# A change to a kernel

A Trainium2 kernel in raw Bass. Each change is traced through the code before it is run; then its result is given, and at the end why.

## The inputs

The reference program's inputs, by name, type and shape:

~~~text
x: float32 [50000, 256]
src: int32 [12500]
dst: int32 [12500]
edge_attr_64: float32 [12500, 64]
edge_weight: float32 [12500]
node_type_100: int32 [50000]
L0_gnn_W_qkv: float32 [768, 256]
L0_gnn_b_qkv: float32 [768]
L0_gnn_W_ff: float32 [256, 256]
L0_gnn_b_ff: float32 [256]
L1_gnn_embed_table: float32 [100, 256]
L1_gnn_W_dist: float32 [64, 256]
L1_gnn_b_dist: float32 [256]
L1_gnn_W_comb: float32 [512, 256]
L1_gnn_b_comb: float32 [256]
~~~

## The kernel

This version passes the check below. Parts that the changes do not touch are left out, as marked.

~~~python
from contextlib import ExitStack
import concourse.bass as bass
from concourse import mybir
import numpy as np
P = 128
ALU = mybir.AluOpType
ACT = mybir.ActivationFunctionType
AX = mybir.AxisListType
F32 = mybir.dt.float32
BF16 = mybir.dt.bfloat16
I32 = mybir.dt.int32
EPS = 1e-5
FAR = 1.0e30
SKIP = float(1 << 20)
CUTOFF = 5.0
def after(eng, sem, count):
    if not (isinstance(count, int) and count < 1):
        eng.wait_ge(sem, count)
def back(h, par, k, unroll=2):
    return h + (par - k) // unroll, (par - k) % unroll
def build(nc, x, src, dst, attr, weight, ntype, w_qkv, b_qkv, w_ff, b_ff, table, w_dist, b_dist, w_comb, b_comb, out):
    N, D = x.shape
    E, RBF = attr.shape
    SPECIES = table.shape[0]
    DC = D // P
    HD = 32
    HPC = P // HD
    SCALE = float(1.0 / np.sqrt(HD))
    ROWS = 4
    STEP = P * ROWS
    SLOTS = 4
    G = -(-N // STEP)
    REST = N - (G - 1) * STEP
    REST_J = 3
    REST_P = REST // REST_J
    assert REST_P * REST_J == REST and REST_P % 16 == 0 and REST_P <= P and G % 2 == 0
    EB = 2 * P
    B = -(-E // EB)
    T = 2 * B
    FULL_T, REST_E = divmod(E, P)
    CHUNKS = 10
    CHUNK = E // CHUNKS
# ... lines 43 to 45 left out
    def sb(name, shape, dt=F32):
        return ctx.enter_context(nc.sbuf_tensor(name, shape, dt))
    def sem(name):
        return ctx.enter_context(nc.semaphore(name))
    def sems(name):
        return [sem(f"{name}{i}") for i in range(2)]
    ps = ctx.enter_context(nc.psum_tensor("ps", [P, 8, 512], F32))
    def bank(k):
        return ps[:, k, :].rearrange("p (c n) -> p c n", c=2)
    ident = sb("ident", [P, P])
# ... lines 56 to 60 left out
    one_col = sb("one_col", [P, 1])
# ... lines 62 to 64 left out
    wc = sb("wc", [P, 2 * DC, D])
    wc_mean = sb("wc_mean", [P, 2 * DC])
    w_mix = sb("w_mix", [P, DC, D])
    bc = sb("bc", [P, D])
    bc_mean = sb("bc_mean", [P, 1])
    bff_row = sb("bff_row", [P, D])
    bff_col = sb("bff_col", [P, DC])
    bqkv = sb("bqkv", [P, 3 * DC])
    w_raw = sb("w_raw", [P, 3 * DC + DC, D])
    wT = sb("wT", [P, DC, 4 * D])
# ... lines 75 to 86 left out
    tyf = sb("tyf", [P, T])
    ty_rows = sb("ty_rows", [T, P])
    ty_idx = sb("ty_idx", [P, SLOTS, 1], I32)
    ty = sb("ty", [P, SLOTS, 1], I32)
    xin = sb("xin", [P, SLOTS, ROWS * D])
# ... lines 92 to 98 left out
    pairs_i, pairs_gt, descents = (early.enter_context(nc.sbuf_tensor(*a)) for a in (
        ("pairs_i", [T, 2, P], I32), ("pairs_gt", [T, P], F32), ("descents", [T, 1], F32)))
    dst_chunk, place, less, tied, early_tied = (early.enter_context(nc.sbuf_tensor(n, [P, CHUNK], dt)) for n, dt in (
        ("dst_chunk", I32), ("place", F32), ("less", F32), ("tied", F32), ("early_tied", F32)))
    s_dst, s_src, edge_i, rank_i = (early.enter_context(nc.sbuf_tensor(n, [P, T], I32)) for n in ("s_dst", "s_src", "edge_i", "rank_i"))
    s_wgt, dst_f, edge_f, rank = (early.enter_context(nc.sbuf_tensor(n, [P, T], F32)) for n in ("s_wgt", "dst_f", "edge_f", "rank"))
    part = early.enter_context(nc.sbuf_tensor("part", [P, 1], F32))
    m_rank, m_src, m_dst = (early.enter_context(nc.sbuf_tensor(n, [P, 1], I32)) for n in ("m_rank", "m_src", "m_dst"))
    m_wgt = early.enter_context(nc.sbuf_tensor("m_wgt", [P, 1], F32))
    m_attr = early.enter_context(nc.sbuf_tensor("m_attr", [P, RBF], F32))
# ... lines 109 to 114 left out
    on = sb("on", [P, SLOTS, ROWS * D])
# ... lines 116 to 155 left out
    s_w = sem("weights_landed")
# ... lines 157 to 160 left out
    s_id = sem("ident_ready")
    s_wchain = sem("weight_arithmetic")
    s_cm = sem("column_mean_ready")
    s_wready = sem("mix_weights_ready")
    s_wtp = sem("weight_transposed")
    s_wtc = sem("weight_copied")
# ... lines 167 to 172 left out
    s_hs = sem("constants_cleared")
    s_wsum = sem("weight_sums")
# ... lines 175 to 180 left out
    o_desc = sem("descents_counted")
    o_sum = sem("descents_summed")
# ... lines 183 to 198 left out
    n_x = [sem(f"node_rows_landed{i}") for i in range(SLOTS)]
# ... lines 200 to 202 left out
    n_tf = sem("type_float")
    n_z = sem("node_z_ready")
    n_tp = sem("node_z_transposed")
    n_tc = sem("node_zT_copied")
# ... lines 207 to 220 left out
    s_w1 = sem("node_weights_landed")
# ... lines 222 to 227 left out
    s_tyt = sem("types_transposed")
    s_tyc = sem("types_copied")
# ... lines 230 to 279 left out
    src_o = nc.dram_tensor("src_o", [E], I32).ap()
    dst_o = nc.dram_tensor("dst_o", [E], I32).ap()
    weight_o = nc.dram_tensor("weight_o", [E], F32).ap()
    attr_o = nc.dram_tensor("attr_o", [E, RBF], F32).ap()
    type_rows = nc.dram_tensor("type_rows", [T * P], F32).ap()
    block = ctx.enter_context(nc.Block())
    x_steps = x[0:(G - 1) * STEP, :].rearrange("(g p j) d -> g p (j d)", p=P, j=ROWS)
# ... lines 287 to 290 left out
    ntype_rows = ntype.rearrange("(n a) -> n a", a=1)
    def inside(g):
        return not isinstance(g, int) or 0 <= g < G
    def size(g):
        return (REST_P, REST_J) if isinstance(g, int) and g == G - 1 else (P, ROWS)
    def node_steps(eng, node, first=0):
        for g in range(first, 2 * SLOTS):
            node(*divmod(g, SLOTS))
        H = (G - 3) // SLOTS
        with eng.Fori(2, H) as h:
            for q in range(SLOTS):
                node(h, q)
        for g in range(SLOTS * H, G):
            node(*divmod(g, SLOTS))
    def within(b):
        return not isinstance(b, int) or 0 <= b < B
    def upto(b):
        return min(b, B) if isinstance(b, int) else b
    def edge_turns(eng, edge):
        for b in range(4):
            edge(*divmod(b, 2))
        with eng.Fori(2, B // 2) as h:
            for par in range(2):
                edge(h, par)
        for b in range(B // 2 * 2, B + 3):
            edge(*divmod(b, 2))
    def own(eng, passed):
        eng.sem_inc(passed, 1)
    @block.sync
    def _(sp):
        with nc.allow_non_contiguous_dma(reason="bias columns, once"):
            sp.dma_start(wc[:], w_comb.rearrange("(c p) n -> p c n", p=P)).then_inc(s_w1, 16)
            sp.dma_start(bc[:], b_comb.rearrange("(a n) -> a n", a=1).to_broadcast([P, D])).then_inc(s_w1, 16)
            sp.dma_start(bff_row[:], b_ff.rearrange("(a n) -> a n", a=1).to_broadcast([P, D])).then_inc(s_w1, 16)
            for g in range(SLOTS):
                sp.dma_start(xin[:, g, :], x_steps[g]).then_inc(n_x[g], 16)
            sp.wait_ge(s_pad, 1)
            for k, a in enumerate((dst, dst[1:E])):
                n = a.shape[0]
                full = n // P
                sp.dma_start(pairs_i[0:full, k, :], a[0:full * P].rearrange("(t p) -> t p", p=P)).then_inc(o_rows, 16)
                sp.dma_start(pairs_i[full:full + 1, k, 0:n - full * P],
                             a[full * P:n].rearrange("(t p) -> t p", t=1)).then_inc(o_rows, 16)
            for to, a in ((src_o, src), (dst_o, dst), (weight_o, weight)):
                sp.dma_start(to.rearrange("(a n) -> a n", n=CHUNK // 2), a.rearrange("(a n) -> a n", n=CHUNK // 2)).then_inc(o_copied, 16)
            sp.dma_start(w_raw[:, 0:3 * DC, :], w_qkv.rearrange("(c p) n -> p c n", p=P)).then_inc(s_w, 16)
            sp.dma_start(w_raw[:, 3 * DC:, :], w_ff.rearrange("(c p) n -> p c n", p=P)).then_inc(s_w, 16)
            sp.dma_start(bff_col[:], b_ff.rearrange("(c p) -> p c", p=P)).then_inc(s_w, 16)
            sp.dma_start(bqkv[:], b_qkv.rearrange("(c p) -> p c", p=P)).then_inc(s_w, 16)
            sp.dma_start(wd[0:RBF, :], w_dist).then_inc(s_w, 16)
            sp.dma_start(wd[RBF:RBF + 1, :], b_dist.rearrange("(a n) -> a n", a=1)).then_inc(s_w, 16)
            sp.dma_start(tab[:], table).then_inc(s_w, 16)
            sp.dma_start(attr_o, attr).then_inc(o_attr, 16)
            sp.wait_ge(o_done, 1)
            for k, a in enumerate((src_o, dst_o, dst_o[1:E])):
                n = a.shape[0]
                full = n // P
                sp.dma_start(rows_i[0:full, k, :], a[0:full * P].rearrange("(t p) -> t p", p=P)).then_inc(s_rows, 16)
                sp.dma_start(rows_i[full:full + 1, k, 0:n - full * P],
                             a[full * P:n].rearrange("(t p) -> t p", t=1)).then_inc(s_rows, 16)
# ... lines 351 to 353 left out
        def load(h, q):
            g = SLOTS * h + q
            sp.wait_ge(n_z, g - SLOTS + 1)
            own(sp, s_sp_passed)
            sp.wait_ge(n_tp, 2 * (g - SLOTS + 1))
            if size(g) == (P, ROWS):
                sp.dma_start(xin[:, q, :], x_steps[g]).then_inc(n_x[q], 16)
            else:
                sp.dma_start(xin[0:REST_P, q, 0:REST_J * D], x_rest).then_inc(n_x[q], 16)
        def store(h, q):
            g = SLOTS * h + q
            sp.wait_ge(n_od, g + 1)
            sp.wait_ge(n_oa, g + 1)
            if size(g) == (P, ROWS):
                sp.dma_start(o_steps[g], on[:, q, :]).then_inc(n_out[q], 16)
            else:
                sp.dma_start(o_rest, on[0:REST_P, q, 0:REST_J * D]).then_inc(n_out[q], 16)
        def node(h, q):
            load(h, q)
            hs, qs = back(h, q, LAG, SLOTS)
            if inside(SLOTS * hs + qs):
                store(hs, qs)
        LAG = 6
        node_steps(sp, node, first=SLOTS)
        for g in range(G - LAG, G):
            store(*divmod(g, SLOTS))
        def row(a, lo, hi):
            return a[lo:hi].rearrange("(a n) -> a n", a=1)
        def edge_loads(h, par):
# ... lines 383 to 396 left out
            sp.dma_start(tybc[:, par, :], type_blocks[b:b + 1, :].to_broadcast([P, EB]) if isinstance(b, int)
                         else type_blocks[bass.ds(b, 1), :].to_broadcast([P, EB])).then_inc(e_tb[par], 16)
            after(sp, e_atc, 3 * (b - 1))
            own(sp, s_sp_passed)
# ... lines 401 to 405 left out
        type_blocks = type_rows.rearrange("(b n) -> b n", n=EB)
        sp.wait_ge(s_tyc, 1)
        sp.dma_start(type_rows.rearrange("(t p) -> t p", p=P), ty_rows[:]).then_inc(s_tys, 16)
        sp.wait_ge(s_tys, 16)
        sp.wait_ge(o_attr, 16)
# ... lines 411 to 419 left out
    def _(pool):
# ... lines 421 to 423 left out
        pool.wait_ge(s_const, 3)
        pool.memset(ident[:], 0.0).then_inc(s_pad, 1)
        pool.memset(neg_half[:], -0.5).then_inc(s_const, 1)
        pool.memset(ones_mean[:], 1.0 / D).then_inc(s_const, 1)
        pool.wait_ge(s_pad, 1)
        pool.affine_select(out=ident[:], in_=ident[:], compare_op=ALU.not_equal, fill=1.0, base=0,
                           pattern=[[-1, P]], channel_multiplier=1).then_inc(s_id, 1)
        pool.wait_ge(s_const, 5)
        def move(t, e0):
            own(pool, s_pool_passed)
            for to, a in ((m_rank, rank_i), (m_src, s_src), (m_dst, s_dst), (m_wgt, s_wgt)):
                pool.tensor_copy(to[:], a[:, t:t + 1] if isinstance(t, int) else a[:, bass.ds(t, 1)]).then_inc(q_col, 1)
            pool.dma_start(m_attr[:], attr[e0:e0 + P, :] if isinstance(t, int) else attr[bass.ds(e0, P), :]).then_inc(q_attr, 16)
            pool.wait_ge(q_col, 4 * (t + 1))
            own(pool, s_pool_passed)
# ... lines 439 to 468 left out
        def z_add(h, q):
            g = SLOTS * h + q
            np_, nj = size(g)
            pool.wait_ge(n_x[q], 16 * (h + 1))
            after(pool, n_st, g - 1)
            z = zin[0:np_, q % 2, 0:nj * D].rearrange("p (j d) -> p j d", j=nj)
            xx = xin[0:np_, q, 0:nj * D].rearrange("p (j d) -> p j d", j=nj)
            bb = bff_row[0:np_, :].rearrange("p (a d) -> p a d", a=1).to_broadcast([np_, nj, D])
            pool.tensor_tensor(z, xx, bb, ALU.add).then_inc(n_z, 1)
        def type_gather(h, q):
            g = SLOTS * h + q
            after(pool, n_ty[q], 16 * h)
            own(pool, s_pool_passed)
            pool.tensor_copy(ty_idx[:, q, :], src_i[:, g:g + 1] if isinstance(g, int) else src_i[:, bass.ds(g, 1)]).then_inc(n_ti, 1)
            pool.wait_ge(n_ti, g + 1)
            after(pool, n_tf, g - SLOTS + 1)
            own(pool, s_pool_passed)
            pool.indirect_dma_start(ty[:, q, :], None, ntype_rows, bass.IndirectOffsetOnAxis(ty_idx[:, q, :], 0)).then_inc(n_ty[q], 16)
        def type_float(h, q):
            g = SLOTS * h + q
            pool.wait_ge(n_ty[q], 16 * (h + 1))
            own(pool, s_pool_passed)
            pool.tensor_copy(tyf[:, g:g + 1] if isinstance(g, int) else tyf[:, bass.ds(g, 1)], ty[:, q, :]).then_inc(n_tf, 1)
        def node(h, q):
            z_add(h, q)
            type_float(*back(h, q, 2, SLOTS))
            type_gather(h, q)
        pool.iota(lane_i[:], [[0, 1]], base=0, channel_multiplier=1).then_inc(s_lane, 1)
        pool.wait_ge(s_w1, 16 * 3)
        z_add(0, 0)
        z_add(0, 1)
        pool.wait_ge(s_idx, 1)
        type_gather(0, 0)
        type_gather(0, 1)
        node_steps(pool, node, first=2)
        for g in range(G - 2, G):
            type_float(g // SLOTS, g % SLOTS)
        pool.wait_ge(n_tf, G)
        def indices(h, par):
            b = 2 * h + par
            after(pool, e_g[par], 64 * h)
            after(pool, e_atc, 3 * (b - 1))
            own(pool, s_pool_passed)
            pool.tensor_copy(idx_b[:, par, :], idx[:, b, :]).then_inc(e_idx, 1)
            pool.tensor_copy(cut_b[:, par, :], cut[:, b, :]).then_inc(e_fc, 1)
        def gathers(h, par):
            b = 2 * h + par
            pool.wait_ge(e_idx, b + 1)
            after(pool, e_xsp, b - 1)
            after(pool, e_xdp, b - 1)
            own(pool, s_pool_passed)
            for t in range(2):
                pool.indirect_dma_start(xs[:, par, t, :], None, x, bass.IndirectOffsetOnAxis(idx_b[:, par, t:t + 1], 0)).then_inc(e_g[par], 16)
                pool.indirect_dma_start(xd[:, par, t, :], None, x, bass.IndirectOffsetOnAxis(idx_b[:, par, 2 + t:3 + t], 0)).then_inc(e_g[par], 16)
        def drop(h, par):
            b = 2 * h + par
            pool.wait_ge(e_m, 2 * (b + 1))
            pool.wait_ge(e_m0, b + 1)
            after(pool, e_raw, b)
            pool.tensor_tensor(ub[:], mx[:, par, :, 0:EB], mx[:, par, :, 1:EB + 1], ALU.subtract).then_inc(e_u, 1)
        def weigh(h, par):
            b = 2 * h + par
            pool.wait_ge(e_ex, b + 1)
            pool.wait_ge(e_v, 2 * (b + 1))
            after(pool, e_num, 2 * b)
            pool.tensor_tensor(ev[:], ex[:], vT[:], ALU.mult).then_inc(e_ev, 1)
        def rstds(b):
            after(pool, e_mv, 2 * upto(b - 1))
            after(pool, e_ss, 2 * upto(b - 2))
            after(pool, e_y, 2 * upto(b - 2))
            after(pool, e_oe, 2 * upto(b - 3))
            own(pool, s_pool_passed)
            pool.tensor_scalar(er_a[:], mom[:, :, 1], 1.0, EPS, ALU.mult, ALU.add).then_inc(e_ra, 1)
            pool.wait_ge(e_ra, b - 1)
            pool.tensor_tensor(er[:], er_a[:], neg_half[:], ALU.pow).then_inc(e_r, 1)
        def scatter_indices(h, par):
            b = 2 * h + par
            own(pool, s_pool_passed)
            pool.tensor_copy(idx_b[:, 2, 2 * par:2 * par + 2], idx[:, b, 4:6]).then_inc(e_sci, 1)
        def scatter(h, par):
            b = 2 * h + par
            pool.wait_ge(e_sci, b + 1)
            pool.wait_ge(e_oe, 2 * (b + 1))
            own(pool, s_pool_passed)
            for t in range(2):
                pool.indirect_dma_start(out, bass.IndirectOffsetOnAxis(idx_b[:, 2, 2 * par + t:2 * par + t + 1], 0), oe[:, par, t, :], None,
                                        bounds_check=N - 1, oob_is_err=False).then_inc(e_sc[par], 16)
# ... lines 556 to 571 left out
            if within(b):
                drop(h, par)
                weigh(h, par)
        indices(0, 0)
        gathers(0, 0)
        edge_turns(pool, edge)
        L = B // 2
        pool.wait_ge(e_sc[0], 16 * 2 * (L + 1))
        pool.wait_ge(e_sc[1], 16 * 2 * L)
    @block.tensor
    def _(pe):
        mm = pe.matmul
        pe.wait_ge(o_desc, 1)
        pe.wait_ge(s_hs, 10)
        mm(ps[0:1, 3, 0:1], descents[:], one_col[0:T, :], start=True, stop=True).then_inc(o_sum, 1)
        pe.wait_ge(s_id, 1)
        pe.wait_ge(s_w, 16 * 7)
        for k in range(DC):
            for r in range(4 * DC):
                pe.transpose(ps[:, 4 + 2 * k + r // 4, (r % 4) * P:(r % 4 + 1) * P],
                             w_raw[:, r, k * P:(k + 1) * P], ident[:]).then_inc(s_wtp, 1)
        pe.wait_ge(s_wchain, 7)
        for k in range(DC):
            last = mm(ps[:, 0, 0:D], ones_mean[:], wc[:, k, :], start=k == 0, stop=k == DC - 1)
        last.then_inc(s_cm, 1)
        pe.wait_ge(s_ef, 1)
        for k in range(4):
            last = pe.transpose(ps[:, 1, k * T:(k + 1) * T], rows_f[:, k, :], ident[0:T, 0:T])
        last.then_inc(s_ep, 1)
        def x_transposes(h, q):
            g = SLOTS * h + q
            np_, nj = size(g)
            pe.wait_ge(n_x[q], 16 * (h + 1))
            for c in range(DC):
                after(pe, n_tc, 2 * (g - 1))
                for j in range(nj):
                    last = pe.transpose(ps[:, 2 * (q % 2) + c, j * P:j * P + np_],
                                        xin[0:np_, q, j * D + c * P:j * D + (c + 1) * P], ident[0:np_, 0:np_])
                last.then_inc(n_tp, 1)
        def z_product(h, q):
            g = SLOTS * h + q
            np_, nj = size(g)
            pe.wait_ge(n_tc, 2 * (g + 1))
            after(pe, n_yy, 2 * (g - 1))
            for j in range(nj):
                for k in range(DC):
                    last = mm(ps[0:np_, 4 + 2 * (q % 2) + j // 2, (j % 2) * D:(j % 2 + 1) * D],
                              zT[:, q % 2, k, j * P:j * P + np_], w_mix[:, k, :], start=k == 0, stop=k == DC - 1)
                if j % 2 == 1 or j == nj - 1:
                    last.then_inc(n_y, 1)
        def node(h, q):
            hn, qn = back(h, q, -1, SLOTS)
            if inside(SLOTS * hn + qn):
                x_transposes(hn, qn)
            z_product(h, q)
        pe.wait_ge(o_flag, 1)
        pe.wait_ge(s_ec, 1)
        pe.wait_ge(s_wtc, 4)
        pe.wait_ge(s_wready, 2)
        x_transposes(0, 0)
        node_steps(pe, node)
        def project(out_bank, weights, moving, done):
            for c in range(2):
                for k in range(DC):
                    last = mm(bank(out_bank)[:, c, :], wT[:, k, weights + c * P:weights + (c + 1) * P], moving[:, k, :],
                              start=k == 0, stop=k == DC - 1)
            last.then_inc(done, 1)
        def edge(h, par):
            b = 2 * h + par
            p1 = 1 - par
            now, one, two = within(b), within(b - 1), within(b - 2)
            if now:
                pe.wait_ge(e_g[par], 64 * (h + 1))
                after(pe, e_emb, b)
                for c in range(DC):
                    for t in range(2):
                        last = pe.transpose(bank(2)[:, c, t * P:(t + 1) * P], xd[:, par, t, c * P:(c + 1) * P], ident[:])
                last.then_inc(e_xdp, 1)
                after(pe, e_z, 2 * (b - 1))
                for c in range(DC):
                    for t in range(2):
                        last = pe.transpose(bank(1)[:, c, t * P:(t + 1) * P], xs[:, par, t, c * P:(c + 1) * P], ident[:])
                last.then_inc(e_xsp, 1)
            if two:
# ... lines 656 to 687 left out
            if now:
# ... lines 689 to 696 left out
                for c in range(2):
                    for s in range(3):
                        last = mm(bank(2)[:, c, :], tab3[:, s, c * P:(c + 1) * P], hot[0:SPECIES, :], start=s == 0, stop=s == 2)
                last.then_inc(e_embp, 1)
                pe.wait_ge(e_prod, 2 * (b + 1))
                after(pe, e_d, b)
                for c in range(2):
                    last = mm(bank(6)[:, c, :], head_sum[:], prod[:, c, :], start=True, stop=True)
                last.then_inc(e_attp, 1)
            if one:
                pe.wait_ge(e_o, upto(b))
                project(1, 3 * D, oT, e_ffp)
                pe.wait_ge(e_agg, 2 * upto(b))
                pe.wait_ge(e_q, 2 * upto(b + 1))
                for t in range(2):
                    for k in range(DC):
                        last = mm(bank(3)[:, t, :], agg[:, p1, k, t * P:(t + 1) * P], wc[:, 2 + k, :], start=k == 0, stop=k == DC - 1)
                last.then_inc(e_aggp, 1)
            if now:
                pe.wait_ge(e_atT, b + 1)
                for c in range(2):
                    last = mm(bank(4)[:, c, :], wd[:, c * P:(c + 1) * P], atT[:], start=True, stop=True)
                last.then_inc(e_wdp, 1)
        pe.wait_ge(n_yy, 2 * G)
        pe.wait_ge(n_tf, G)
        pe.transpose(ps[0:T, 7, 0:P], tyf[:], ident[:]).then_inc(s_tyt, 1)
        pe.wait_ge(s_tyc, 1)
        edge_turns(pe, edge)
    @block.scalar
    def _(act):
        for k in range(DC):
            for r in range(2):
                act.wait_ge(s_wtp, 8 * k + 4 * r + 4)
                act.activation(wT[:, k, r * 512:(r + 1) * 512], ps[:, 4 + 2 * k + r, :], ACT.Copy).then_inc(s_wtc, 1)
        act.wait_ge(s_echain, 7)
        act.activation(ct[:, 3, :], ct[:, 2, :], ACT.Sin, bias=half_pi[:], scale=-float(np.pi) / CUTOFF).then_inc(s_sin, 1)
        def zT_copy(h, q):
            g = SLOTS * h + q
            for c in range(DC):
                act.wait_ge(n_tp, 2 * g + c + 1)
                after(act, n_y, 2 * (g - 1))
                act.activation(zT[:, q % 2, c, :], ps[:, 2 * (q % 2) + c, :], ACT.Identity, bias=bff_col[:, c:c + 1]).then_inc(n_tc, 1)
        def std1(h, q):
            g = SLOTS * h + q
            np_, nj = size(g)
            act.wait_ge(n_mv, g + 1)
            after(act, n_r1, g - SLOTS + 1)
            act.activation(sd1[0:np_, q, 0:nj], mv[0:np_, q, 0:nj, 1], ACT.Sqrt, bias=eps_col[0:np_, :]).then_inc(n_s1, 1)
        def squares(h, q):
            g = SLOTS * h + q
            np_, nj = size(g)
            after(act, n_s2, g)
            for j in range(nj):
                if j % 2 == 0:
                    act.wait_ge(n_yy, 2 * g + j // 2 + 1)
                last = act.activation(junk[0:np_, j, :], yn[0:np_, q, j * D:(j + 1) * D], ACT.Square,
                                      scale=float(D ** -0.5), accum_out=ss[0:np_, q, j:j + 1])
            last.then_inc(n_ss, 1)
            act.wait_ge(n_ss, g + 1)
            after(act, n_r2, g - SLOTS + 1)
            act.activation(sd2[0:np_, q, 0:nj], ss[0:np_, q, 0:nj], ACT.Sqrt, bias=eps_col[0:np_, :]).then_inc(n_s2, 1)
        def final(h, q):
            g = SLOTS * h + q
            np_, nj = size(g)
            act.wait_ge(n_r2, g + 1)
            after(act, n_out[q], 16 * h)
            for j in range(2):
                last = act.activation(on[0:np_, q, j * D:(j + 1) * D], yn[0:np_, q, j * D:(j + 1) * D], ACT.Copy,
                                      scale=r2[0:np_, q, j:j + 1])
            last.then_inc(n_oa, 1)
        def node(h, q):
            g = SLOTS * h + q
            if inside(g + 1):
                zT_copy(*back(h, q, -1, SLOTS))
                std1(*back(h, q, -1, SLOTS))
            if inside(g - 1):
                final(*back(h, q, 1, SLOTS))
            squares(h, q)
        zT_copy(0, 0)
        std1(0, 0)
        node_steps(act, node)
        final(*divmod(G - 1, SLOTS))
        def edge(h, par):
            b = 2 * h + par
            p2 = par
            h3, p3 = back(h, par, 3)
            last = isinstance(b, int) and b == B - 1
            if within(b):
                act.wait_ge(e_xdp, b + 1)
                after(act, e_z, 2 * (b - 1))
                act.activation(xdT[:, par].rearrange("p c n -> p (c n)"), ps[:, 2, :], ACT.Copy).then_inc(e_xdc, 1)
                act.wait_ge(e_xsp, b + 1)
                after(act, e_vp, b)
                act.activation(xsT[:].rearrange("p c n -> p (c n)"), ps[:, 1, :], ACT.Copy).then_inc(e_xsc, 1)
                act.wait_ge(e_at[par], 16 * (h + (2 if last else 1)))
                act.wait_ge(e_fc, b + 1)
                after(act, e_atp, b)
                for t in range(2):
                    act.activation(atc[:, t, 0:RBF], at[:, par, t, :], ACT.Copy, scale=cut_b[:, par, t:t + 1]).then_inc(e_atc, 1)
                act.activation(atc[:, :, RBF], cut_b[:, par, 0:2], ACT.Copy).then_inc(e_atc, 1)
            if within(b - 1):
                act.wait_ge(e_rd, upto(b))
                after(act, e_rdp, upto(b - 1))
                act.activation(rdx[:].rearrange("p t c (h a) -> p (t c h) a", a=HD),
                               rd[:].rearrange("p t c (h a) -> p (t c h) a", a=1).to_broadcast([P, 4 * HPC, HD]), ACT.Copy).then_inc(e_rdx, 1)
            if within(b - 3):
                act.wait_ge(e_r, b - 1)
                after(act, e_sc[p3], 32 * h3)
                for t in range(2):
                    act.activation(oe[:, p3, t, :], ye[:, p3, t, :], ACT.Copy, scale=er[:, 2 + t:3 + t]).then_inc(e_oe, 1)
            if within(b - 2):
                act.wait_ge(e_y, 2 * upto(b - 1))
# ... lines 809 to 812 left out
            if within(b):
# ... lines 814 to 821 left out
                act.wait_ge(e_atp, b + 1)
                after(act, e_wdp, b)
                act.activation(atT[:], ps[0:RBF + 1, 0, 0:EB], ACT.Copy).then_inc(e_atT, 1)
                act.wait_ge(e_embp, b + 1)
                after(act, e_msg, b)
                act.activation(emb[:].rearrange("p c n -> p (c n)"), ps[:, 2, :], ACT.Copy).then_inc(e_emb, 1)
                act.wait_ge(e_d, b + 1)
                after(act, e_ev, b)
                act.activation(ex[:], dlt[:], ACT.Exp, scale=SCALE).then_inc(e_ex, 1)
                act.wait_ge(e_u, b + 1)
                after(act, e_resc, b)
                act.activation(raw[:], ub[:], ACT.Exp, scale=SCALE).then_inc(e_raw, 1)
        act.wait_ge(s_tyt, 1)
        act.activation(ty_rows[:], ps[0:T, 7, 0:P], ACT.Copy).then_inc(s_tyc, 1)
        edge_turns(act, edge)
    @block.vector
    def _(dve):
        dve.memset(head_sum[:], 0.0).then_inc(s_hs, 1)
        dve.memset(half_pi[:], float(np.pi) / 2).then_inc(s_hs, 1)
        for a in (mx, den, num, agg):
            dve.memset(a[:, 1], 0.0).then_inc(s_hs, 1)
        dve.memset(dwin[:, 0, 0:1], -5).then_inc(s_hs, 1)
        dve.memset(eps_col[:], EPS).then_inc(s_hs, 1)
        dve.memset(one_col[:], 1.0).then_inc(s_hs, 1)
        dve.memset(mom[:], 1.0).then_inc(s_hs, 1)
        dve.wait_ge(s_hs, 10)
        for q in range(HPC):
            dve.memset(head_sum[q * HD:(q + 1) * HD, q * HD:(q + 1) * HD], 1.0).then_inc(s_hs, 1)
        dve.wait_ge(o_rows, 16 * 4)
        dve.tensor_tensor(pairs_gt[:], pairs_i[:, 0, :], pairs_i[:, 1, :], ALU.is_gt).then_inc(o_gt, 1)
        dve.wait_ge(o_gt, 1)
        dve.tensor_reduce(descents[:], pairs_gt[:], AX.X, ALU.add).then_inc(o_desc, 1)
        dve.wait_ge(o_sum, 1)
        dve.tensor_copy(unsorted[:], ps[0:1, 3, 0:1]).then_inc(o_flag, 1)
        dve.wait_ge(o_flag, 1)
        def compare(c, t):
            n = 5 * (c * T + t)
            d, e, r = (a[:, bass.ds(t, 1)] for a in (dst_f, edge_f, rank))
            dve.tensor_scalar(less[:], dst_chunk[:], d, None, ALU.is_lt).then_inc(q_step, 1)
            dve.tensor_scalar(tied[:], dst_chunk[:], d, None, ALU.is_equal).then_inc(q_step, 1)
            dve.wait_ge(q_step, n + 2)
            own(dve, s_dve_passed)
            dve.scalar_tensor_tensor(out=early_tied[:], in0=place[:], scalar=e, in1=tied[:], op0=ALU.is_lt, op1=ALU.mult).then_inc(q_step, 1)
            dve.wait_ge(q_step, n + 3)
            own(dve, s_dve_passed)
            dve.tensor_tensor(less[:], less[:], early_tied[:], ALU.add).then_inc(q_step, 1)
            dve.wait_ge(q_step, n + 4)
            own(dve, s_dve_passed)
            dve.tensor_reduce(part[:], less[:], AX.X, ALU.add).then_inc(q_part, 1)
            dve.wait_ge(q_part, c * T + t + 1)
            own(dve, s_dve_passed)
            dve.tensor_tensor(r, r, part[:], ALU.add).then_inc(q_step, 1)
            dve.wait_ge(q_step, n + 5)
            own(dve, s_dve_passed)
        with dve.If(dve.value_load(unsorted[0:1, 0:1], min_val=0, max_val=E) > 1):
# ... lines 877 to 881 left out
            dve.tensor_copy(dst_f[:], s_dst[:]).then_inc(q_base, 1)
            dve.wait_ge(q_base, 4)
            with dve.Fori(0, CHUNKS) as c:
                dve.wait_ge(q_chunk, 16 * (c + 1))
                own(dve, s_dve_passed)
                with dve.Fori(0, T) as t:
                    compare(c, t)
                dve.tensor_scalar(edge_f[:], edge_f[:], -float(CHUNK), None, ALU.add).then_inc(q_shift, 1)
                dve.wait_ge(q_shift, c + 1)
                own(dve, s_dve_passed)
                dve.sem_inc(q_used, 1)
            dve.tensor_copy(rank_i[:], rank[:]).then_inc(q_rank, 1)
        dve.wait_ge(s_w1, 16 * 3)
        dve.wait_ge(s_id, 1)
        for c in range(DC):
            dve.tensor_tensor(wc[:, c, c * P:(c + 1) * P], wc[:, c, c * P:(c + 1) * P], ident[:], ALU.add).then_inc(s_wchain, 1)
        dve.wait_ge(s_wchain, 2)
        dve.tensor_reduce(wc_mean[:], wc[:], AX.X, ALU.add).then_inc(s_wsum, 1)
        dve.tensor_reduce(bc_mean[:], bc[:], AX.X, ALU.add).then_inc(s_wsum, 1)
        dve.wait_ge(s_wsum, 2)
        dve.tensor_scalar(wc_mean[:], wc_mean[:], 1.0 / D, None, ALU.mult).then_inc(s_wsum, 1)
        dve.tensor_scalar(bc_mean[:], bc_mean[:], 1.0 / D, None, ALU.mult).then_inc(s_wsum, 1)
        dve.wait_ge(s_wsum, 4)
        for c in range(2 * DC):
            dve.tensor_scalar(wc[:, c, :], wc[:, c, :], wc_mean[:, c:c + 1], None, ALU.subtract).then_inc(s_wchain, 1)
        dve.tensor_scalar(bc[:], bc[:], bc_mean[:], None, ALU.subtract).then_inc(s_wchain, 1)
        dve.wait_ge(s_cm, 1)
        for c in range(DC):
            dve.tensor_tensor(w_mix[:, c, :], wc[:, c, :], ps[:, 0, 0:D], ALU.subtract).then_inc(s_wready, 1)
        dve.wait_ge(s_rows, 16 * 8)
        dve.tensor_copy(rows_f[:, 0:3, :], rows_i[:]).then_inc(s_ef, 1)
        dve.wait_ge(s_ep, 1)
        dve.tensor_copy(cols[:].rearrange("p k t -> p (k t)"), ps[:, 1, 0:4 * T]).then_inc(s_ec, 1)
        dve.wait_ge(s_ec, 1)
        dve.scalar_tensor_tensor(out=ct[:, 0, :], in0=cols[:, 3, :], scalar=-1.0, in1=cols[:, 3, :], op0=ALU.mult, op1=ALU.max).then_inc(s_echain, 1)
        dve.wait_ge(s_echain, 1)
        dve.tensor_scalar(ct_i[:], ct[:, 0, :], 0.5 / CUTOFF, None, ALU.mult).then_inc(s_echain, 1)
        dve.wait_ge(s_echain, 2)
        dve.tensor_copy(ct[:, 1, :], ct_i[:]).then_inc(s_echain, 1)
        dve.wait_ge(s_echain, 3)
        dve.scalar_tensor_tensor(out=ct[:, 2, :], in0=ct[:, 1, :], scalar=-2.0 * CUTOFF, in1=ct[:, 0, :], op0=ALU.mult, op1=ALU.add).then_inc(s_echain, 1)
        dve.wait_ge(s_echain, 4)
        dve.scalar_tensor_tensor(out=ct[:, 0, :], in0=ct[:, 2, :], scalar=-1.0, in1=ct[:, 2, :], op0=ALU.mult, op1=ALU.max).then_inc(s_echain, 1)
        dve.wait_ge(s_echain, 5)
        dve.tensor_scalar(ct[:, 1, :], ct[:, 0, :], -1.0, 2.0 * CUTOFF, ALU.mult, ALU.add).then_inc(s_echain, 1)
        dve.wait_ge(s_echain, 6)
        dve.tensor_tensor(ct[:, 2, :], ct[:, 0, :], ct[:, 1, :], ALU.min).then_inc(s_echain, 1)
        dve.wait_ge(s_sin, 1)
        dve.tensor_scalar(ct[:, 0, :], ct[:, 3, :], 0.5, 0.5, ALU.mult, ALU.add).then_inc(s_echain, 1)
        dve.tensor_tensor(ct[:, 1, :], cols[:, 1, :], cols[:, 2, :], ALU.is_equal).then_inc(s_echain, 1)
        dve.wait_ge(s_echain, 9)
        def pairs(a):
            return a.rearrange("p (b t) -> p b t", t=2)
        dve.scalar_tensor_tensor(out=cut[:], in0=pairs(cols[:, 3, :]), scalar=CUTOFF, in1=pairs(ct[:, 0, :]), op0=ALU.is_lt, op1=ALU.mult).then_inc(s_echain, 1)
        dve.scalar_tensor_tensor(out=idx[:, :, 4:6], in0=pairs(ct[:, 1, :]), scalar=SKIP, in1=pairs(cols[:, 1, :]), op0=ALU.mult, op1=ALU.add).then_inc(s_echain, 1)
        dve.tensor_scalar(src_i[:], cols[:, 0, :], 0.0, None, ALU.max).then_inc(s_echain, 1)
        for k in range(2):
            dve.tensor_scalar(idx[:, :, 2 * k:2 * k + 2], pairs(cols[:, k, :]), 0.0, None, ALU.max).then_inc(s_echain, 1)
        dve.wait_ge(s_echain, 14)
        dve.wait_ge(s_w, 16 * 7)
        dve.tensor_copy(tab3[:, 0, :], tab[:]).then_inc(s_tab, 1)
        dve.wait_ge(s_tab, 1)
        dve.tensor_tensor(tab_res[:], tab[:], tab3[:, 0, :], ALU.subtract).then_inc(s_tab, 1)
        dve.wait_ge(s_tab, 2)
        dve.tensor_copy(tab3[:, 1, :], tab_res[:]).then_inc(s_tab, 1)
        dve.wait_ge(s_tab, 3)
        dve.tensor_tensor(tab[:], tab_res[:], tab3[:, 1, :], ALU.subtract).then_inc(s_tab, 1)
        dve.wait_ge(s_tab, 4)
        dve.tensor_copy(tab3[:, 2, :], tab[:]).then_inc(s_tab, 1)
        dve.wait_ge(s_tab, 5)
        dve.wait_ge(s_lane, 1)
        dve.tensor_copy(lane[:], lane_i[:]).then_inc(s_idx, 1)
        def stats(h, q):
            g = SLOTS * h + q
            np_, nj = size(g)
            dve.wait_ge(n_z, g + 1)
            after(dve, n_mv, g - SLOTS + 1)
            for j in range(nj):
                last = dve.bn_stats(stat[0:np_, q, j, :], zin[0:np_, q % 2, j * D:(j + 1) * D])
            last.then_inc(n_st, 1)
        def moments(h, q):
            g = SLOTS * h + q
            np_, nj = size(g)
            dve.wait_ge(n_st, g + 1)
            after(dve, n_s1, g - SLOTS + 1)
            own(dve, s_dve_passed)
            for j in range(nj):
                last = dve.bn_aggr(mv[0:np_, q, j, :], stat[0:np_, q, j, :])
            last.then_inc(n_mv, 1)
        def rstd1(h, q):
            g = SLOTS * h + q
            np_, nj = size(g)
            dve.wait_ge(n_s1, g + 1)
            after(dve, n_yy, 2 * (g - SLOTS + 1))
            dve.reciprocal(r1[0:np_, q, 0:nj], sd1[0:np_, q, 0:nj]).then_inc(n_r1, 1)
# ... lines 977 to 991 left out
        def rstd2(h, q):
            g = SLOTS * h + q
            np_, nj = size(g)
            dve.wait_ge(n_s2, g + 1)
            after(dve, n_od, g - SLOTS + 1)
            after(dve, n_oa, g - SLOTS + 1)
            dve.reciprocal(r2[0:np_, q, 0:nj], sd2[0:np_, q, 0:nj]).then_inc(n_r2, 1)
        def final(h, q):
            g = SLOTS * h + q
            np_, nj = size(g)
            dve.wait_ge(n_r2, g + 1)
            dve.wait_ge(n_yy, 2 * (g + 1))
            after(dve, n_out[q], 16 * h)
            for j in range(2, nj):
                last = dve.tensor_scalar(on[0:np_, q, j * D:(j + 1) * D], yn[0:np_, q, j * D:(j + 1) * D],
                                         r2[0:np_, q, j:j + 1], None, ALU.mult)
            last.then_inc(n_od, 1)
        def node(h, q):
            g = SLOTS * h + q
            y(h, q)
            if inside(g - 1):
                final(*back(h, q, 1, SLOTS))
            if inside(g + 2):
                stats(*back(h, q, -2, SLOTS))
            if inside(g + 1):
                rstd1(*back(h, q, -1, SLOTS))
            if inside(g + 2):
                moments(*back(h, q, -2, SLOTS))
            rstd2(h, q)
# ... lines 1021 to 1026 left out
        def edge(h, par):
# ... lines 1028 to 1041 left out
            if two:
                dve.wait_ge(e_aggp, upto(b - 1))
                after(dve, e_y, 2 * upto(b - 2))
                dve.tensor_tensor(t2[:], bank(3), bc[:].rearrange("p (a d) -> p a d", a=1).to_broadcast([P, 2, D]), ALU.add).then_inc(e_t2, 1)
            if one:
                dve.wait_ge(e_wdp, upto(b))
                dve.wait_ge(e_emb, upto(b))
                after(dve, e_agg, 2 * upto(b - 1))
                dve.tensor_tensor(msg[:], bank(4), emb[:], ALU.mult).then_inc(e_msg, 1)
                dve.wait_ge(e_msg, upto(b))
                after(dve, e_aggp, upto(b - 2))
                for c in range(2):
                    dve.tensor_tensor_scan(out=agg[:, p1, c, :], data0=same[:, p1, :], data1=msg[:, c, :],
                                           initial=agg[:, 1 - p1, c, EB - 1:EB], op0=ALU.mult, op1=ALU.add).then_inc(e_agg, 1)
            if one:
                dve.wait_ge(e_denp, upto(b))
                after(dve, e_rdx, upto(b - 1))
                dve.reciprocal(rd[:].rearrange("p t c h -> p (t c h)"), ps[:, 7, :].rearrange("p (a f) -> p a f", f=HD)[:, :, 0]).then_inc(e_rd, 1)
            if two:
                dve.wait_ge(e_mixp, upto(b - 1))
# ... lines 1062 to 1064 left out
                for t in range(2):
                    dve.scalar_tensor_tensor(out=ye[:, p2, t, :], in0=bank(5)[:, t, :], scalar=er[:, t:t + 1], in1=t2[:, t, :],
                                             op0=ALU.mult, op1=ALU.add).then_inc(e_y, 1)
            if now:
                dve.wait_ge(e_tb[par], 16 * (h + 1))
                after(dve, e_embp, b)
                dve.tensor_scalar(hot[0:SPECIES, :], tybc[0:SPECIES, par, :], lane[0:SPECIES, 0:1], None, ALU.is_equal).then_inc(e_hot, 1)
                dve.wait_ge(e_dw[par], 16 * (h + 1))
                dve.tensor_tensor(same[:, par, :], dwin[:, par, 1:EB + 1], dwin[:, par, 0:EB], ALU.is_equal).then_inc(e_same, 1)
                dve.wait_ge(e_same, b + 1)
                dve.tensor_scalar(neg[:, par, :], same[:, par, :], -1.0, FAR, ALU.add, ALU.mult).then_inc(e_neg, 1)
                dve.wait_ge(e_kp, b + 1)
                after(dve, e_attp, b)
                for c in range(2):
                    dve.wait_ge(e_q, 2 * b + c + 1)
                    dve.scalar_tensor_tensor(out=prod[:, c, :], in0=bank(4)[:, c, :], scalar=bqkv[:, 2 + c:3 + c], in1=qT[:, c, :],
                                             op0=ALU.add, op1=ALU.mult).then_inc(e_prod, 1)
            if one:
                dve.wait_ge(e_rdp, upto(b))
                dve.wait_ge(e_num, 2 * upto(b))
                after(dve, e_ffp, upto(b - 1))
                dve.tensor_tensor(oT[:], bank(7), num[:, p1], ALU.mult).then_inc(e_o, 1)
            if now:
                after(dve, e_m, 2 * b)
# ... lines 1089 to 1093 left out
                for c in range(2):
                    dve.tensor_tensor_scan(out=mx[:, par, c, 1:EB + 1], data0=neg[:, par, :], data1=bank(6)[:, c, :],
                                           initial=mx[:, par, c, 0:1], op0=ALU.add, op1=ALU.max).then_inc(e_m, 1)
                dve.wait_ge(e_m, 2 * (b + 1))
                after(dve, e_ex, b)
                dve.tensor_tensor(dlt[:], bank(6), mx[:, par, :, 1:EB + 1], ALU.subtract).then_inc(e_d, 1)
            if one:
                dve.wait_ge(e_ffp, upto(b))
                after(dve, e_mixp, upto(b - 1))
                for c in range(2):
                    dve.scalar_tensor_tensor(out=zeT[:, c, :], in0=bank(1)[:, c, :], scalar=bff_col[:, c:c + 1], in1=xdT[:, p1, c, :],
                                             op0=ALU.add, op1=ALU.add).then_inc(e_z, 1)
            if now:
                dve.wait_ge(e_raw, b + 1)
                after(dve, e_num, 2 * b)
                dve.scalar_tensor_tensor(out=resc[:], in0=raw[:], scalar=1.0,
                                         in1=same[:, par, :].rearrange("p (a n) -> p a n", a=1).to_broadcast([P, 2, EB]),
                                         op0=ALU.min, op1=ALU.mult).then_inc(e_resc, 1)
                dve.wait_ge(e_resc, b + 1)
                dve.wait_ge(e_ex, b + 1)
                after(dve, e_denp, b - 1)
                after(dve, e_den, 2 * b)
                for c in range(2):
                    dve.tensor_tensor_scan(out=den[:, par, c, :], data0=resc[:, c, :], data1=ex[:, c, :],
                                           initial=den[:, 1 - par, c, EB - 1:EB], op0=ALU.mult, op1=ALU.add).then_inc(e_den, 1)
                dve.wait_ge(e_ev, b + 1)
                after(dve, e_num, 2 * b)
                for c in range(2):
                    dve.tensor_tensor_scan(out=num[:, par, c, :], data0=resc[:, c, :], data1=ev[:, c, :],
                                           initial=num[:, 1 - par, c, EB - 1:EB], op0=ALU.mult, op1=ALU.add).then_inc(e_num, 1)
        edge_turns(dve, edge)
    ctx.close()
_INS = ["x", "src", "dst", "edge_attr_64", "edge_weight", "node_type_100", "L0_gnn_W_qkv", "L0_gnn_b_qkv", "L0_gnn_W_ff",
        "L0_gnn_b_ff", "L1_gnn_embed_table", "L1_gnn_W_dist", "L1_gnn_b_dist", "L1_gnn_W_comb", "L1_gnn_b_comb"]
def kernel(**inputs):
# ... lines 1129 to 1134 left out
    for name in _INS:
        a = _np.ascontiguousarray(inputs[name])
        arrays[f"in_{name}_dram"] = a
        args.append(nc.dram_tensor(f"in_{name}_dram", a.shape, _mybir.dt.from_np(a.dtype), kind="ExternalInput").ap())
    out = nc.dram_tensor("out_dram", inputs["x"].shape, _mybir.dt.float32, kind="ExternalOutput").ap()
# ... lines 1140 to 1143 left out
~~~

## The check

Each version is built for the chip and then run in the instruction-level simulator with its race detector on. The run must end, and the outputs must be finite and agree with the reference within bounds. A version can fail by a data race, a semaphore race, a deadlock, NaN or inf, wrong values, a read of memory that it has not written, or a refusal by the build. The simulator fills memory that was never written with NaN and refuses most reads of bytes that still belong to an earlier tile.

## Change 1, to the kernel above

~~~diff
--- before.py
+++ after.py
@@ -322,8 +322,7 @@
             sp.dma_start(wc[:], w_comb.rearrange("(c p) n -> p c n", p=P)).then_inc(s_w1, 16)
             sp.dma_start(bc[:], b_comb.rearrange("(a n) -> a n", a=1).to_broadcast([P, D])).then_inc(s_w1, 16)
             sp.dma_start(bff_row[:], b_ff.rearrange("(a n) -> a n", a=1).to_broadcast([P, D])).then_inc(s_w1, 16)
-            for g in range(SLOTS):
-                sp.dma_start(xin[:, g, :], x_steps[g]).then_inc(n_x[g], 16)
+            sp.dma_start(bff_col[:], b_ff.rearrange("(c p) -> p c", p=P)).then_inc(s_w1, 16)
             sp.wait_ge(s_pad, 1)
             for k, a in enumerate((dst, dst[1:E])):
                 n = a.shape[0]
@@ -331,11 +330,12 @@
                 sp.dma_start(pairs_i[0:full, k, :], a[0:full * P].rearrange("(t p) -> t p", p=P)).then_inc(o_rows, 16)
                 sp.dma_start(pairs_i[full:full + 1, k, 0:n - full * P],
                              a[full * P:n].rearrange("(t p) -> t p", t=1)).then_inc(o_rows, 16)
+            for g in range(SLOTS):
+                sp.dma_start(xin[:, g, :], x_steps[g]).then_inc(n_x[g], 16)
             for to, a in ((src_o, src), (dst_o, dst), (weight_o, weight)):
                 sp.dma_start(to.rearrange("(a n) -> a n", n=CHUNK // 2), a.rearrange("(a n) -> a n", n=CHUNK // 2)).then_inc(o_copied, 16)
             sp.dma_start(w_raw[:, 0:3 * DC, :], w_qkv.rearrange("(c p) n -> p c n", p=P)).then_inc(s_w, 16)
             sp.dma_start(w_raw[:, 3 * DC:, :], w_ff.rearrange("(c p) n -> p c n", p=P)).then_inc(s_w, 16)
-            sp.dma_start(bff_col[:], b_ff.rearrange("(c p) -> p c", p=P)).then_inc(s_w, 16)
             sp.dma_start(bqkv[:], b_qkv.rearrange("(c p) -> p c", p=P)).then_inc(s_w, 16)
             sp.dma_start(wd[0:RBF, :], w_dist).then_inc(s_w, 16)
             sp.dma_start(wd[RBF:RBF + 1, :], b_dist.rearrange("(a n) -> a n", a=1)).then_inc(s_w, 16)
@@ -494,7 +494,7 @@
             type_float(*back(h, q, 2, SLOTS))
             type_gather(h, q)
         pool.iota(lane_i[:], [[0, 1]], base=0, channel_multiplier=1).then_inc(s_lane, 1)
-        pool.wait_ge(s_w1, 16 * 3)
+        pool.wait_ge(s_w1, 16 * 4)
         z_add(0, 0)
         z_add(0, 1)
         pool.wait_ge(s_idx, 1)
@@ -581,19 +581,14 @@
     @block.tensor
     def _(pe):
         mm = pe.matmul
-        pe.wait_ge(o_desc, 1)
-        pe.wait_ge(s_hs, 10)
-        mm(ps[0:1, 3, 0:1], descents[:], one_col[0:T, :], start=True, stop=True).then_inc(o_sum, 1)
         pe.wait_ge(s_id, 1)
-        pe.wait_ge(s_w, 16 * 7)
-        for k in range(DC):
-            for r in range(4 * DC):
-                pe.transpose(ps[:, 4 + 2 * k + r // 4, (r % 4) * P:(r % 4 + 1) * P],
-                             w_raw[:, r, k * P:(k + 1) * P], ident[:]).then_inc(s_wtp, 1)
         pe.wait_ge(s_wchain, 7)
         for k in range(DC):
             last = mm(ps[:, 0, 0:D], ones_mean[:], wc[:, k, :], start=k == 0, stop=k == DC - 1)
         last.then_inc(s_cm, 1)
+        pe.wait_ge(o_desc, 1)
+        pe.wait_ge(s_hs, 10)
+        mm(ps[0:1, 3, 0:1], descents[:], one_col[0:T, :], start=True, stop=True).then_inc(o_sum, 1)
         pe.wait_ge(s_ef, 1)
         for k in range(4):
             last = pe.transpose(ps[:, 1, k * T:(k + 1) * T], rows_f[:, k, :], ident[0:T, 0:T])
@@ -623,10 +618,13 @@
             hn, qn = back(h, q, -1, SLOTS)
             if inside(SLOTS * hn + qn):
                 x_transposes(hn, qn)
+            else:
+                pe.wait_ge(n_tf, G)
+                pe.wait_ge(n_tc, 2 * (G - 1))
+                pe.transpose(ps[0:T, 2 * (G % 2), 0:P], tyf[:], ident[:]).then_inc(s_tyt, 1)
             z_product(h, q)
         pe.wait_ge(o_flag, 1)
         pe.wait_ge(s_ec, 1)
-        pe.wait_ge(s_wtc, 4)
         pe.wait_ge(s_wready, 2)
         x_transposes(0, 0)
         node_steps(pe, node)
@@ -718,16 +716,16 @@
                     last = mm(bank(4)[:, c, :], wd[:, c * P:(c + 1) * P], atT[:], start=True, stop=True)
                 last.then_inc(e_wdp, 1)
         pe.wait_ge(n_yy, 2 * G)
-        pe.wait_ge(n_tf, G)
-        pe.transpose(ps[0:T, 7, 0:P], tyf[:], ident[:]).then_inc(s_tyt, 1)
+        pe.wait_ge(s_w, 16 * 6)
+        for k in range(DC):
+            for r in range(4 * DC):
+                pe.transpose(ps[:, 4 + 2 * k + r // 4, (r % 4) * P:(r % 4 + 1) * P],
+                             w_raw[:, r, k * P:(k + 1) * P], ident[:]).then_inc(s_wtp, 1)
         pe.wait_ge(s_tyc, 1)
+        pe.wait_ge(s_wtc, 4)
         edge_turns(pe, edge)
     @block.scalar
     def _(act):
-        for k in range(DC):
-            for r in range(2):
-                act.wait_ge(s_wtp, 8 * k + 4 * r + 4)
-                act.activation(wT[:, k, r * 512:(r + 1) * 512], ps[:, 4 + 2 * k + r, :], ACT.Copy).then_inc(s_wtc, 1)
         act.wait_ge(s_echain, 7)
         act.activation(ct[:, 3, :], ct[:, 2, :], ACT.Sin, bias=half_pi[:], scale=-float(np.pi) / CUTOFF).then_inc(s_sin, 1)
         def zT_copy(h, q):
@@ -771,7 +769,11 @@
                 std1(*back(h, q, -1, SLOTS))
             if inside(g - 1):
                 final(*back(h, q, 1, SLOTS))
+            if not inside(g + 1):
+                act.wait_ge(s_tyt, 1)
+                act.activation(ty_rows[:], ps[0:T, 2 * (G % 2), 0:P], ACT.Copy).then_inc(s_tyc, 1)
             squares(h, q)
+        act.wait_ge(s_w1, 16 * 4)
         zT_copy(0, 0)
         std1(0, 0)
         node_steps(act, node)
@@ -831,8 +833,10 @@
                 act.wait_ge(e_u, b + 1)
                 after(act, e_resc, b)
                 act.activation(raw[:], ub[:], ACT.Exp, scale=SCALE).then_inc(e_raw, 1)
-        act.wait_ge(s_tyt, 1)
-        act.activation(ty_rows[:], ps[0:T, 7, 0:P], ACT.Copy).then_inc(s_tyc, 1)
+        for k in range(DC):
+            for r in range(2):
+                act.wait_ge(s_wtp, 8 * k + 4 * r + 4)
+                act.activation(wT[:, k, r * 512:(r + 1) * 512], ps[:, 4 + 2 * k + r, :], ACT.Copy).then_inc(s_wtc, 1)
         edge_turns(act, edge)
     @block.vector
     def _(dve):
@@ -847,10 +851,27 @@
         dve.wait_ge(s_hs, 10)
         for q in range(HPC):
             dve.memset(head_sum[q * HD:(q + 1) * HD, q * HD:(q + 1) * HD], 1.0).then_inc(s_hs, 1)
+        dve.wait_ge(s_w1, 16 * 4)
+        dve.wait_ge(s_id, 1)
+        for c in range(DC):
+            dve.tensor_tensor(wc[:, c, c * P:(c + 1) * P], wc[:, c, c * P:(c + 1) * P], ident[:], ALU.add).then_inc(s_wchain, 1)
+        dve.wait_ge(s_wchain, 2)
+        dve.tensor_reduce(wc_mean[:], wc[:], AX.X, ALU.add).then_inc(s_wsum, 1)
+        dve.tensor_reduce(bc_mean[:], bc[:], AX.X, ALU.add).then_inc(s_wsum, 1)
+        dve.wait_ge(s_wsum, 2)
+        dve.tensor_scalar(wc_mean[:], wc_mean[:], 1.0 / D, None, ALU.mult).then_inc(s_wsum, 1)
+        dve.tensor_scalar(bc_mean[:], bc_mean[:], 1.0 / D, None, ALU.mult).then_inc(s_wsum, 1)
+        dve.wait_ge(s_wsum, 4)
+        for c in range(2 * DC):
+            dve.tensor_scalar(wc[:, c, :], wc[:, c, :], wc_mean[:, c:c + 1], None, ALU.subtract).then_inc(s_wchain, 1)
+        dve.tensor_scalar(bc[:], bc[:], bc_mean[:], None, ALU.subtract).then_inc(s_wchain, 1)
         dve.wait_ge(o_rows, 16 * 4)
         dve.tensor_tensor(pairs_gt[:], pairs_i[:, 0, :], pairs_i[:, 1, :], ALU.is_gt).then_inc(o_gt, 1)
         dve.wait_ge(o_gt, 1)
         dve.tensor_reduce(descents[:], pairs_gt[:], AX.X, ALU.add).then_inc(o_desc, 1)
+        dve.wait_ge(s_cm, 1)
+        for c in range(DC):
+            dve.tensor_tensor(w_mix[:, c, :], wc[:, c, :], ps[:, 0, 0:D], ALU.subtract).then_inc(s_wready, 1)
         dve.wait_ge(o_sum, 1)
         dve.tensor_copy(unsorted[:], ps[0:1, 3, 0:1]).then_inc(o_flag, 1)
         dve.wait_ge(o_flag, 1)
@@ -891,23 +912,6 @@
                 own(dve, s_dve_passed)
                 dve.sem_inc(q_used, 1)
             dve.tensor_copy(rank_i[:], rank[:]).then_inc(q_rank, 1)
-        dve.wait_ge(s_w1, 16 * 3)
-        dve.wait_ge(s_id, 1)
-        for c in range(DC):
-            dve.tensor_tensor(wc[:, c, c * P:(c + 1) * P], wc[:, c, c * P:(c + 1) * P], ident[:], ALU.add).then_inc(s_wchain, 1)
-        dve.wait_ge(s_wchain, 2)
-        dve.tensor_reduce(wc_mean[:], wc[:], AX.X, ALU.add).then_inc(s_wsum, 1)
-        dve.tensor_reduce(bc_mean[:], bc[:], AX.X, ALU.add).then_inc(s_wsum, 1)
-        dve.wait_ge(s_wsum, 2)
-        dve.tensor_scalar(wc_mean[:], wc_mean[:], 1.0 / D, None, ALU.mult).then_inc(s_wsum, 1)
-        dve.tensor_scalar(bc_mean[:], bc_mean[:], 1.0 / D, None, ALU.mult).then_inc(s_wsum, 1)
-        dve.wait_ge(s_wsum, 4)
-        for c in range(2 * DC):
-            dve.tensor_scalar(wc[:, c, :], wc[:, c, :], wc_mean[:, c:c + 1], None, ALU.subtract).then_inc(s_wchain, 1)
-        dve.tensor_scalar(bc[:], bc[:], bc_mean[:], None, ALU.subtract).then_inc(s_wchain, 1)
-        dve.wait_ge(s_cm, 1)
-        for c in range(DC):
-            dve.tensor_tensor(w_mix[:, c, :], wc[:, c, :], ps[:, 0, 0:D], ALU.subtract).then_inc(s_wready, 1)
         dve.wait_ge(s_rows, 16 * 8)
         dve.tensor_copy(rows_f[:, 0:3, :], rows_i[:]).then_inc(s_ef, 1)
         dve.wait_ge(s_ep, 1)
@@ -938,7 +942,7 @@
         for k in range(2):
             dve.tensor_scalar(idx[:, :, 2 * k:2 * k + 2], pairs(cols[:, k, :]), 0.0, None, ALU.max).then_inc(s_echain, 1)
         dve.wait_ge(s_echain, 14)
-        dve.wait_ge(s_w, 16 * 7)
+        dve.wait_ge(s_w, 16 * 6)
         dve.tensor_copy(tab3[:, 0, :], tab[:]).then_inc(s_tab, 1)
         dve.wait_ge(s_tab, 1)
         dve.tensor_tensor(tab_res[:], tab[:], tab3[:, 0, :], ALU.subtract).then_inc(s_tab, 1)
~~~

### Trace

1. The hunks in order.
   - SP: `bff_col` moves from `s_w` to `s_w1`. The four `xin` loads (`n_x[0..3]`) move behind the `pairs_i` loads.
   - Pool: the wait on `s_w1` goes from 48 to 64.
   - PE start: the weight transposes (banks 4 to 7, `s_wtp`) leave. The mean product (bank 0, `s_cm`) now precedes the descent sum (bank 3, `o_sum`).
   - PE node: the `tyf` transpose goes into the last node step, in bank `2 * (G % 2)`. The wait `s_wtc` 4 leaves the start.
   - PE after nodes: `s_w` 96, eight-per-k transposes, `s_tyc`, `s_wtc` 4.
   - ACT: the `wT` copies move after the nodes, the `ty_rows` copy moves into the last node, and a wait on `s_w1` 64 is added.
   - DVE: the `wc`, `bc` and `w_mix` chain moves before the `If`, and `s_w` goes from 112 to 96.

2. Semaphore totals. `s_w1` receives `wc`, `bc`, `bff_row`, `bff_col`: 4 * 16 = 64, all issued before SP's `wait_ge(s_pad, 1)`. `s_w` receives two `w_raw` loads, `bqkv`, two `wd` loads and `tab`: 6 * 16 = 96. Every printed wait asks for exactly the full sum, so no partial sum of several DMAs can meet one. The Trainium skill's page on DMA says that only the full increment means the data landed. Both totals agree.

3. Who covers `bff_col` now? ACT reads it in `zT_copy` as bias. Formerly it was covered through `s_wtp`, behind PE's `s_w` wait. Now `act.wait_ge(s_w1, 16 * 4)` stands before `zT_copy(0, 0)`. DVE reads it in `zeT`, behind its own `s_w1` 64. Covered on both engines.

4. What else rode on the removed ACT waits? `bqkv`, if read in ACT's left-out edge lines, is still behind `s_wtp`, since ACT waits for 4, 8, 12, 16 before `edge_turns`, and PE's transposes follow `s_w` 96. `half_pi` and `eps_col` are memset before DVE's `s_hs` 10, and ACT's first wait `s_echain` 7 follows that on DVE. PE reads `wd` behind `s_w` 96. DVE reads `bqkv` and `tab` behind 96. Each still has a writer ordered before it.

5. Can the start deadlock? DVE waits `s_w1` and `s_id`. `s_id` comes from Pool after `s_const` 3 and `s_pad`. That same `s_pad` increment already had to precede `o_rows`, hence `o_flag`, so `s_id` does not need the flag. `s_wchain` gets 2 + 4 + 1 = 7. PE waits 7, issues the mean product and gives `s_cm`. DVE meanwhile waits `o_rows` 64 and gives `o_desc`, then waits `s_cm`, which needs nothing from `o_desc`. PE then waits `o_desc` (given) and `s_hs` 10, and gives `o_sum`. DVE writes `w_mix`, then waits `o_sum`. No cycle.

6. Inside the moved DVE chain: `wc_mean` is reduced behind `s_wchain` 2, scaled behind `s_wsum` 2, used behind `s_wsum` 4. `w_mix` reads `wc` after `s_cm`, itself after `s_wchain` 7. `ones_mean` is memset by Pool before the `affine_select` that gives `s_id`. Core k serves the same partitions in both and takes its share of the second after its share of the first, so completion of the select covers the memset; PE waits for `s_id`. That edge did not change.

7. Early PSUM. Bank 0 is read by DVE for `w_mix` while PE may write bank 3: different banks. Bank 3 is read behind `o_sum`. Bank 1 takes the `rows_f` transposes and is read behind `s_ep`. `x_transposes(0, 0)` writes banks 0 and 1 after `s_wready` 2 and `s_ec` 1. `x_transposes(0, 1)` writes 2 and 3 after `o_flag`. Banks 4 to 7 have no earlier user before the nodes now, so dropping `s_wtc` 4 there exposes nothing.

8. When does the new `else` fire? Under `Fori(2, H)`, H = (G - 3) // 4, the index is not an int and `inside` is true, so no `else`. 4H is at most G - 3, so step G - 1 is always in the Python tail. The branch fires once, for g = G - 1; the ACT test `not inside(g + 1)` fires once likewise. `s_tyt` and `s_tyc` each get one increment.

9. Is bank 0 free there? G is even, so `2 * (G % 2)` is 0. The last writer is `x_transposes(G-2)`, with q % 2 = 0, banks 0 and 1. Its reader `zT_copy(G-2)` brings `n_tc` to 2(G - 1), exactly the new wait. `x_transposes(G-1)` used banks 2 and 3. A middle trip such as g = 8 never touches this branch. ACT reads bank 0 while PE's `z_product(G-1)` writes 6 and 7. PE's edge work begins after `s_tyc`. Free and guarded.

10. Could PE's `n_tf` G wait close a cycle? Pool's last `type_float` calls need `z_add(G-1)`: `n_st` of G - 2, from `stats(G-3)` at DVE node G - 5, whose `y` needs products PE already issued. `load(G-1)` needs `n_z` G - 4 and `n_tp` 2(G - 4), both reached before. The stores ahead of it on SP go only to G - 8. None needs `z_product(G-1)`. No cycle by this route.

11. ACT in its last step: `final(G-2)` needs `n_r2` G - 1, from `rstd2(G-2)`, which needs `squares(G-2)` and `y(G-2)`, all from the product PE finished issuing before the branch. It also needs `n_out` for step G - 6, which SP stores after its loads, requiring `n_od` and `n_oa` of G - 5. Then `s_tyt` arrives, the copy runs, and `squares(G-1)` follows the product. The chain moves.

12. Moved weight transposes. PE waits `n_yy` 2G first, so `y` has finished the printed node products in banks 4 to 7. Write targets are 4 + 2k + r // 4: k = 0 gives 4, 5 and k = 1 gives 6, 7. ACT's thresholds 4, 8, 12, 16 each name a complete bank; PE then writes the next one. MATMULs complete in order by the skill's TensorE page, so the count identifies the bank. PE waits `s_wtc` 4 before edges reuse banks or read `wT`. `w_raw` and `wT` come from `sb` on `ctx`, so they live to the end.

13. `xin` is allocated before the early buffers, and its delayed loads still give each `n_x` 16; `load` begins at step 4. `ty_rows` is read by SP behind `s_tyc`. The later `descents` product still precedes `o_flag`. Left-out lines might hold another wait on `s_w`; no verdict is drawn from that.

14. The riskiest new access is the `tyf` transpose into bank 0 in mid-pipeline, closed by `pe.wait_ge(n_tc, 2 * (G - 1))` and, for the data, `pe.wait_ge(n_tf, G)`. No printed line leaves a fault, so a pass is the forecast.

Verdict before the run: it passes the check (chance of passing: 88 in 100).

### Result

The version passed the check.

## Why change 1 passed

A near version failed with a data race:

~~~text
RaceCondition: Single-core race (core 0)
READ(bff_col) without proper synchronization with prior op WRITE(bff_col) that updates weights_landed to 48, but this READ only waited on weights_landed >= 0. The prior op is SDMA packets on HWDGE queue of SP (qSPDynamicHW) engines 0,1,2,3,4,5,6,7,8,9,10,11,12,13,14,15 (#16 on engine 0).
Prior Instruction I-69 :  SP DMACopy out=[dt.float32@bff_col_set:[[2, 128], [1, 2], [1, 1]]] in=[dt.float32@in_L0_gnn_b_ff_dram_set:[[1, 128], [128, 2], [1, 1]]] queue=qSPDynamicHW mode=Copy oob_is_err=True cce_op=AluOpType.bypass single_packet=False ant_dge_precooked=True  update:S[weights_landed]+=16
[cut]
~~~

From that version to this one (the hunks that bear on the fault; 4 others are left out):

~~~diff
--- before.py
+++ after.py
@@ -323,4 +323,5 @@
             sp.dma_start(bc[:], b_comb.rearrange("(a n) -> a n", a=1).to_broadcast([P, D])).then_inc(s_w1, 16)
             sp.dma_start(bff_row[:], b_ff.rearrange("(a n) -> a n", a=1).to_broadcast([P, D])).then_inc(s_w1, 16)
+            sp.dma_start(bff_col[:], b_ff.rearrange("(c p) -> p c", p=P)).then_inc(s_w1, 16)
             sp.wait_ge(s_pad, 1)
             for k, a in enumerate((dst, dst[1:E])):
@@ -336,5 +337,4 @@
             sp.dma_start(w_raw[:, 0:3 * DC, :], w_qkv.rearrange("(c p) n -> p c n", p=P)).then_inc(s_w, 16)
             sp.dma_start(w_raw[:, 3 * DC:, :], w_ff.rearrange("(c p) n -> p c n", p=P)).then_inc(s_w, 16)
-            sp.dma_start(bff_col[:], b_ff.rearrange("(c p) -> p c", p=P)).then_inc(s_w, 16)
             sp.dma_start(bqkv[:], b_qkv.rearrange("(c p) -> p c", p=P)).then_inc(s_w, 16)
             sp.dma_start(wd[0:RBF, :], w_dist).then_inc(s_w, 16)
@@ -774,4 +774,5 @@
                 act.activation(ty_rows[:], ps[0:T, 2 * (G % 2), 0:P], ACT.Copy).then_inc(s_tyc, 1)
             squares(h, q)
+        act.wait_ge(s_w1, 16 * 4)
         zT_copy(0, 0)
         std1(0, 0)
~~~

The easiest place to break was `bff_col`. ACT reads it as a bias in `zT_copy`. In the passing kernel ACT first waited on `s_wtp`, which PE raised only after `pe.wait_ge(s_w, 16 * 7)`, so the load of `bff_col` was covered indirectly. The change moves the weight transposes and the `wT` copies behind the node steps, and that cover goes with them.

The near version kept the load on `s_w` and had no ACT wait that covered it before `zT_copy(0, 0)`. Its message says so: the READ of `bff_col` "only waited on weights_landed >= 0", while the DMA writes it. The message does not name the reader; it is likely the `zT_copy` activation.

This version loads `bff_col` with `.then_inc(s_w1, 16)` and puts `act.wait_ge(s_w1, 16 * 4)` before `zT_copy(0, 0)`. Four loads raise `s_w1` to 64, so the wait needs all of them in full. The deciding rule, from the message, is that a read must be ordered after the DMA's write. The Trainium skill's DMA page adds that only the full increment means that the data has landed. The counts elsewhere follow: `s_w` has six loads left and its printed waits ask for 96.

On a chip. No chip run of this version is shown, and a pass in the simulator leaves that open.

The trace in hindsight. The forecast was right. Step 3 decided it: it names the lost cover through `s_wtp` and the ACT wait that replaces it, and step 2's sums, 64 and 96, recount correctly. Step 10 says "the stores ahead of it on SP go only to G - 8". `node` runs `load` and then `store` with `LAG = 6`, so before `load(G-1)` the last store is the one of node G - 2, for step G - 2 - 6 = G - 8; that count holds. Step 11 says `n_out` for step G - 6 requires "`n_od` and `n_oa` of G - 5", which also matches `g + 1`. Step 4 rests partly on left-out ACT edge lines, and step 12 on the left-out `y`. The pass settles the doubts over cycles in steps 5, 10 and 11 for the simulator only.

To carry over. When a block with waits is moved later on an engine, list every buffer that the engine reads before the block's new place, and check that each DMA-loaded one, such as a bias column, is still covered there, for instance by a wait for its full semaphore count or indirectly through another engine that waited for it.
